# Four-layer graph network with eight-head attention over sixteen 512-node graphs

A Trainium2 kernel in raw Bass, and a series of changes to it. Each change is traced through the code, then its result is given.

The kernel runs four graph layers, each followed by a row normalisation into `X`: a two-step propagation, an eight-head attention layer, and two adjacency-product layers. Large products split an operand into a float16 high part, mostly taken by the scalar engine, and a low part, mostly taken by the vector engine as a difference. In the attention layer every compute engine walks the same slot schedule: `slot` calls each operation at its lag, unit operations before tile operations, over a first pass of 32 slots, a `Fori` over the remaining graphs and a tail. The eight PSUM banks have fixed roles there, with `bO` being bank 5 and `bY` bank 7. Only counting semaphores order the engines, each wait naming how many increments must already have happened.

## The inputs

The reference program's inputs, by name, type and shape:

~~~text
x: float32 [16, 512, 64]
adj: float32 [512, 512]
L0_gnn_net_params: float32 [8192]
L1_gnn_Wh: float32 [8, 64, 128]
L1_gnn_bh: float32 [8, 128]
L1_gnn_W_out: float32 [1024, 64]
L1_gnn_b_out: float32 [64]
L2_gnn_weight: float32 [320, 64]
L2_gnn_bias: float32 [64]
L3_gnn_weight_self: float32 [64, 64]
L3_gnn_weight_neighbor: float32 [64, 64]
L3_gnn_bias: float32 [64]
~~~

## The kernel

This version passes the check below.

~~~python
from contextlib import ExitStack
import concourse.bass as bass
from concourse import mybir
ALU = mybir.AluOpType
ACT = mybir.ActivationFunctionType
F32 = mybir.dt.float32
F16 = mybir.dt.float16
BF16 = mybir.dt.bfloat16
AX = mybir.AxisListType.X
P = 128
B = 16
N = 512
F = 64
NB = N // P
H = 8
D = 128
PAIRS = B // 2
COLS = B * F
EPS = 1e-5
SLOPE = 0.01
NEG = -1e16
S_SCALE = 2.0 ** -6
P_SCALE = 2.0 ** 4
H_SCALE = 2.0 ** -3
Q_SCALE = 2.0 ** -4
ARENA = 38912
SEMAPHORES = """
    ld_adj ld_x ld_w ld_b stored
    zeroed consts bd_sum bd_ready wo wd adjx
    at_ps at_hi at_lo wt_ps wt_sb g_ps g_hi g_lo
    xt_ps xt_sb proj_ps q_hi q_done f_done am_ps am_ev xb q1_hi q1_lo
    r_ready mean_sum mean_neg cen sq var_sum var_eps sd rs x_ready
    xd xvh xvl pt_ps u_hi u_lo h2_hi xhh xll
    y_ps y_hi y_lo s_ps s_max s_neg s_exp s_rec s_norm t_ps p_hi p_lo
    av_ps u_sb o_ps bhs c_small c_sb c_hi c_lo h2_ps h2_sb
    pm_cols pm_rows xh2 xl2 xv2h xv2l no_ps g2 lr
"""
L_SCORE = 8
L_EXP = 10
L_NORM = 11
L_TR = 13
U_PREP = 0
U_PROJ = 4
U_AV = 19
U_EVAC = 20
U_OUT = 23
U_CAT = 24
U_SPLIT = 25
U_H2 = 28
U_H2E = 29
TAIL = 32
T_RING = 4
P_RING = 8
V_RING = 8
HEAD_SLOTS = NB * H
def build(nc, x, adj, net, wh, bh, w_out, b_out, w2, b2, w_self, w_nb, b3, out):
    with ExitStack() as ctx:
        def sb(name, shape, dt):
            return ctx.enter_context(nc.sbuf_tensor(name, shape, dt))
        X = sb("X", [P, NB, COLS], F32)
        ADJX = sb("ADJX", [P, NB, N], F32)
        MASK = sb("MASK", [P, NB, N], BF16)
        ATh = sb("ATh", [P, NB, N], F16)
        ATl = sb("ATl", [P, NB, N], F16)
        BD = sb("BD", [P, 7, P], F32)
        ident = sb("ident", [P, P], F32)
        identb = sb("identb", [P, P], BF16)
        IIh = sb("IIh", [P, P], F16)
        II = sb("II", [P, P], F32)
        IIs = sb("IIs", [P, F], F32)
        bout = sb("bout", [P, F], F32)
        bias2 = sb("bias2", [P, F], F32)
        bias3 = sb("bias3", [P, F], F32)
        bhT = sb("bhT", [P, H], F32)
        bhP = sb("bhP", [P, H], F32)
        bhS = sb("bhS", [P, H], F32)
        GS = sb("GS", [P, H, P], F16)
        Wa = sb("Wa", [P, H, D], F16)
        Wb = sb("Wb", [P, H, D], F16)
        WO = sb("WO", [P, H, P], F16)
        stat = sb("stat", [P, 2, 8, B], F32)
        mx = sb("mx", [P, V_RING], F32)
        negm = sb("negm", [P, V_RING], F32)
        rsum = sb("rsum", [P, V_RING], F32)
        rinv = sb("rinv", [P, V_RING], F32)
        arena = sb("arena", [P, ARENA], F32)
        top = [0]
        def part(words, dt=F32):
            a = arena[:, top[0]:top[0] + words]
            top[0] += words
            assert top[0] <= ARENA, top[0]
            return a if dt == F32 else a.bitcast(dt)
        ADJ = part(NB * N).rearrange("p (i m) -> p i m", i=NB)
        WRAW = part(9 * F).rearrange("p (k f) -> p k f", k=9)
        WH2 = part(H * D).rearrange("p (h d) -> p h d", h=H)
        WT = part(H * P).rearrange("p (h d) -> p h d", h=H)
        WOR = part(H * F).rearrange("p (h d) -> p h d", h=H)
        tmpw = part(2 * F).rearrange("p (k f) -> p k f", k=2)
        Qh = part(NB * COLS, F16).rearrange("p (s j c) -> p s j c", s=2, j=NB)
        Ql = part(NB * COLS, F16).rearrange("p (s j c) -> p s j c", s=2, j=NB)
        XT = part(2 * N).rearrange("p (e n) -> p e n", e=2)
        Z = part(NB * COLS).rearrange("p (i c) -> p i c", i=NB)
        F1 = Z
        XB = part(NB * COLS).rearrange("p (i c) -> p i c", i=NB)
        EV = part(2 * COLS).rearrange("p (e c) -> p e c", e=2)
        R = part(2 * COLS).rearrange("p (e c) -> p e c", e=2)
        CEN = part(2 * COLS).rearrange("p (e c) -> p e c", e=2)
        SQ = part(COLS)
        top[0] = 0
        XHH = part(B * N // 2, F16).rearrange("p (b n) -> p b n", b=B)
        G2 = arena[:, 0:NB * COLS].rearrange("p (i c) -> p i c", i=NB)
        XLL = part(B * N // 2, F16).rearrange("p (b n) -> p b n", b=B)
        XV = part(B * N // 2, F16).rearrange("p (b j c) -> p b j c", b=B, j=NB)
        PH = part(N * NB, F16).rearrange("p (e j n) -> p e j n", e=2, j=NB)
        PL = part(N * NB, F16).rearrange("p (e j n) -> p e j n", e=2, j=NB)
        H2h = part(B * N // 2, F16).rearrange("p (b n) -> p b n", b=B)
        H2l = part(B * N // 2, F16).rearrange("p (b n) -> p b n", b=B)
        PR = part(P_RING * N).rearrange("p (r m) -> p r m", r=P_RING)
        TS = part(T_RING * N).rearrange("p (r m) -> p r m", r=T_RING)
        US = part(2 * N).rearrange("p (e n) -> p e n", e=2)
        UA = part(N, F16).rearrange("p (e n) -> p e n", e=2)
        UB = part(N, F16).rearrange("p (e n) -> p e n", e=2)
        CS = part(N)
        C32 = part(N)
        CH = part(N, F16).rearrange("p (e n) -> p e n", e=2)
        CL = part(N, F16).rearrange("p (e n) -> p e n", e=2)
        YS = part(N, F16).rearrange("p (e n) -> p e n", e=2)
        XD = part(N).rearrange("p (i c) -> p i c", i=NB)
        XHH2 = part(N, F16).rearrange("p (e n) -> p e n", e=2)
        XLL2 = part(N, F16).rearrange("p (e n) -> p e n", e=2)
        PS = ctx.enter_context(nc.psum_tensor("PS", [P, 8, N], F32))
        bS = [PS[:, 0, :], PS[:, 1, :]]
        bT = [PS[:, 2, :], PS[:, 3, :]]
        bU, bO, bH, bY = PS[:, 4, :], PS[:, 5, :], PS[:, 6, :], PS[:, 7, :]
        S = {name: ctx.enter_context(nc.semaphore(name)) for name in SEMAPHORES.split()}
        def wait(eng, name, value):
            if isinstance(value, int) and value <= 0:
                return
            eng.wait_ge(S[name], value)
            if eng is nc.gpsimd and not isinstance(value, int):
                eng.nop(nofuse=True)
        block = ctx.enter_context(nc.Block())
        class At:
            def __init__(self, phase, it):
                self.heads = phase == "heads"
                self.it = it
                self.base = HEAD_SLOTS * it if self.heads else 2 * NB * it + HEAD_SLOTS * B
                self.ubase = H * it if self.heads else 2 * it + H * B
            def graph(self, u):
                return self.it + u // H if self.heads else 2 * self.it + u
        def slot(s, at, tile_ops, unit_ops, low, high):
            for op, lag in unit_ops:
                if (s - lag) % NB == 0 and low <= s - lag < high:
                    op(at, (s - lag) // NB)
            for op, lag in tile_ops:
                if low <= s - lag < high:
                    op(at, s - lag)
        def attention(eng, tile_ops, head_ops, out_ops):
            far = 1 << 20
            for s in range(HEAD_SLOTS):
                slot(s, At("heads", 0), tile_ops, head_ops, 0, far)
            with eng.Fori(1, B) as it:
                for s in range(HEAD_SLOTS):
                    slot(s, At("heads", it), tile_ops, head_ops, -far, far)
            for s in range(TAIL):
                slot(s, At("heads", B), tile_ops, head_ops, -far, 0)
                slot(s, At("out", 0), tile_ops, out_ops, 0, far)
            with eng.Fori(TAIL // (2 * NB), B // 2) as it:
                for s in range(2 * NB):
                    slot(s, At("out", it), tile_ops, out_ops, -far, far)
            for s in range(TAIL):
                slot(s, At("out", B // 2), tile_ops, out_ops, -far, 0)
        @block.sync
        def _(sp):
            sp.dma_start(ADJ, adj.rearrange("(i p) m -> p i m", p=P)).then_inc(S["ld_adj"], 16)
            for i in range(NB):
                sp.dma_start(X[:, i, :].rearrange("p (b f) -> p b f", b=B),
                             x.rearrange("b (i p) f -> i p b f", p=P)[i]).then_inc(S["ld_x"], 16)
            for half in (0, 1):
                rows = slice(F * half, F * half + F)
                sp.dma_start(WRAW[rows, 0:2, :], net.rearrange("(l f g) -> f l g", f=F, g=F)).then_inc(S["ld_w"], 16)
                sp.dma_start(WRAW[rows, 2:7, :], w2.rearrange("(k f) o -> f k o", f=F)).then_inc(S["ld_w"], 16)
                sp.dma_start(WRAW[rows, 7, :], w_self).then_inc(S["ld_w"], 16)
                sp.dma_start(WRAW[rows, 8, :], w_nb).then_inc(S["ld_w"], 16)
                sp.dma_start(WH2[rows, :, :], wh.rearrange("h c d -> c h d")).then_inc(S["ld_w"], 16)
            sp.dma_start(WOR, w_out.rearrange("(h d) o -> d h o", d=D)).then_inc(S["ld_w"], 16)
            sp.dma_start(bhT[:, :], bh.rearrange("h d -> d h"), allow_slow_non_contiguous=True).then_inc(S["ld_b"], 16)
            for dst, src in ((bout, b_out), (bias2, b2), (bias3, b3)):
                sp.dma_start(dst[:, :], src.rearrange("(a f) -> a f", a=1).broadcast_to([P, F])).then_inc(S["ld_b"], 16)
            for i in range(NB):
                sp.wait_ge(S["x_ready"], 3 * NB + i + 1)
                sp.dma_start(out.rearrange("b (i p) f -> i p b f", p=P)[i],
                             X[:, i, :].rearrange("p (b f) -> p b f", b=B)).then_inc(S["stored"], 16)
            sp.wait_ge(S["stored"], 16 * NB)
        LD_W = 11 * 16
        LD_B = 4 * 16
        PROJ = [[0], [1], [2, 3, 4], [6, 5]]
        FB = [[6, 7], [0, 1]]
        A_OF_P = [0, 1, 2, 4]
        QSET = [0, 1, 0, 1, 0]
        HALF = COLS // 2
        def cols(p):
            return slice(P * p, P * p + P)
        def halfc(c):
            return slice(HALF * c, HALF * c + HALF)
        def blocks(bank):
            return PS[:, bank, :].rearrange("p (i c) -> p i c", i=NB)
        def groups(ap):
            return ap.rearrange("p (b f) -> p b f", b=B)
        @block.gpsimd
        def _(pool):
            pool.memset(ident[:, :], 0.0).then_inc(S["zeroed"], 1)
            pool.memset(II[:, :], 0.0).then_inc(S["zeroed"], 1)
            pool.memset(BD[:, :, :], 0.0).then_inc(S["zeroed"], 1)
            pool.wait_ge(S["zeroed"], 3)
            pool.affine_select(out=ident[:, :], in_=ident[:, :], compare_op=ALU.not_equal, fill=1.0,
                               base=0, pattern=[[-1, P]], channel_multiplier=1).then_inc(S["consts"], 1)
            for k, base in enumerate((0, F, -F)):
                pool.wait_ge(S["consts"], 1 + k)
                pool.affine_select(out=II[:, :], in_=II[:, :], compare_op=ALU.not_equal, fill=1.0,
                                   base=base, pattern=[[-1, P]], channel_multiplier=1).then_inc(S["consts"], 1)
            pool.wait_ge(S["consts"], 4)
            pool.tensor_copy(identb[:, :], ident[:, :]).then_inc(S["consts"], 1)
            pool.tensor_copy(IIh[:, :], II[:, :]).then_inc(S["consts"], 1)
            pool.tensor_scalar(IIs[:, :], II[:, 0:F], 1.0 / (P_SCALE * H_SCALE), None, ALU.mult).then_inc(S["consts"], 1)
            pool.wait_ge(S["ld_w"], LD_W)
            pool.tensor_copy(WO[:, :, 0:F], WOR).then_inc(S["wo"], 1)
            pool.wait_ge(S["wo"], 1)
            pool.tensor_tensor(WO[:, :, F:P], WOR, WO[:, :, 0:F], ALU.subtract).then_inc(S["wo"], 1)
            pool.tensor_copy(Wa[:, :, :], WH2).then_inc(S["wd"], 1)
            pool.tensor_copy(Wb[:, :, :], WH2).then_inc(S["wd"], 1)
            pool.wait_ge(S["wd"], 2)
            pool.tensor_tensor(Wb[F:P, :, :], WH2[F:P], Wa[F:P, :, :], ALU.subtract).then_inc(S["wd"], 1)
            pool.wait_ge(S["wd"], 3)
            def centre(ln):
                for i in range(NB):
                    n = NB * ln + i
                    pool.wait_ge(S["mean_sum"], n + 1)
                    pool.tensor_scalar(stat[:, i % 2, 1, :], stat[:, i % 2, 0, :], -1.0 / F, None, ALU.mult)\
                        .then_inc(S["mean_neg"], 1)
                    pool.wait_ge(S["mean_neg"], n + 1)
                    wait(pool, "x_ready", n - 1)
                    pool.tensor_tensor(groups(CEN[:, i % 2, :]), groups(R[:, i % 2, :]),
                                       stat[:, i % 2, 1, :].unsqueeze(2).broadcast_to([P, B, F]), ALU.add)\
                        .then_inc(S["cen"], 1)
            centre(0)
            pool.wait_ge(S["x_ready"], NB)
            def twice(at, u):
                if u % H == 0:
                    b = at.graph(u)
                    wait(pool, "pt_ps", b)
                    wait(pool, "xvl", b)
                    for half in (0, 1):
                        pool.tensor_copy(XD[:, :, F * half:F * half + F],
                                         X[:, :, :].rearrange("p i (b f) -> p b i f", b=B)[:, b]).then_inc(S["xd"], 1)
            def values(at, u):
                if u % H == 0:
                    b = at.graph(u)
                    wait(pool, "xd", 2 * b + 2)
                    pool.tensor_copy(XV[:, b, :, 0:F], XD[:, :, 0:F]).then_inc(S["xvh"], 1)
                    wait(pool, "xvh", b + 1)
                    pool.tensor_tensor(XV[:, b, :, F:P], XD[:, :, 0:F], XV[:, b, :, 0:F], ALU.subtract)\
                        .then_inc(S["xvl"], 1)
            def negate(at, l):
                k = at.base + l
                wait(pool, "s_exp", k - V_RING + 1)
                wait(pool, "s_max", k + 1)
                r = l % V_RING
                pool.tensor_scalar(negm[:, r:r + 1], mx[:, r:r + 1], -1.0, None, ALU.mult).then_inc(S["s_neg"], 1)
            def norm(at, l):
                wait(pool, "s_rec", at.base + l + 1)
                r = l % V_RING
                pool.tensor_scalar(PR[:, l % P_RING, :], PR[:, l % P_RING, :], rinv[:, r:r + 1], P_SCALE,
                                   ALU.mult, ALU.mult).then_inc(S["s_norm"], 1)
            def split_cat(at, u):
                wait(pool, "c_hi", at.ubase + u + 1)
                pool.tensor_tensor(CL[:, u % 2, :], C32, CH[:, u % 2, :], ALU.subtract).then_inc(S["c_lo"], 1)
            attention(pool, [(norm, L_NORM), (negate, L_SCORE)],
                      [(twice, U_PREP), (values, U_PREP + 2), (split_cat, U_SPLIT)], [])
            centre(1)
            for s, bias in ((2, bias2), (3, bias3)):
                pool.wait_ge(S["ld_b"], LD_B)
                pool.wait_ge(S["x_ready"], NB * s)
                for i in range(NB):
                    pool.tensor_tensor(groups(XB[:, i, :]), groups(X[:, i, :]),
                                       bias[:, :].unsqueeze(1).broadcast_to([P, B, F]), ALU.add).then_inc(S["xb"], 1)
                centre(s)
        @block.scalar
        def _(act):
            for j in range(NB):
                act.wait_ge(S["at_ps"], j + 1)
                act.activation(ATh[:, j, :], PS[:, j, :], ACT.Copy).then_inc(S["at_hi"], 1)
            for q in range(2):
                act.wait_ge(S["wt_ps"], q + 1)
                act.activation(WT[:, 4 * q:4 * q + 4, :], blocks(4 + q), ACT.Copy).then_inc(S["wt_sb"], 1)
            for q in range(2):
                act.wait_ge(S["g_ps"], q + 1)
                act.activation(GS[:, 4 * q:4 * q + 4, :], blocks(6 + q), ACT.Copy, scale=S_SCALE).then_inc(S["g_hi"], 1)
            def p_stage(s):
                def take_xt(p):
                    n = PAIRS * s + p
                    act.wait_ge(S["xt_ps"], n + 1)
                    wait(act, "proj_ps", n - 1)
                    act.activation(XT[:, n % 2, :], PS[:, 2 + n % 2, :], ACT.Copy).then_inc(S["xt_sb"], 1)
                take_xt(0)
                for p in range(PAIRS):
                    n = PAIRS * s + p
                    if p + 1 < PAIRS:
                        take_xt(p + 1)
                    act.wait_ge(S["proj_ps"], n + 1)
                    act.activation(Qh[:, QSET[A_OF_P[s]], :, cols(p)], blocks(4 + n % 2), ACT.Copy).then_inc(S["q_hi"], 1)
            def spread(ln, before):
                for i in range(NB + 1):
                    if i < NB:
                        before(i)
                    if i:
                        n = NB * ln + i - 1
                        e = (i - 1) % 2
                        act.wait_ge(S["cen"], n + 1)
                        wait(act, "var_sum", n)
                        act.activation(SQ, CEN[:, e, :], ACT.Square).then_inc(S["sq"], 1)
                        act.wait_ge(S["var_eps"], n + 1)
                        act.activation(stat[:, e, 4, :], stat[:, e, 3, :], ACT.Sqrt).then_inc(S["sd"], 1)
            p_stage(0)
            for i in range(NB):
                for c in (0, 1):
                    act.wait_ge(S["am_ps"], 2 * i + c + 1)
                    act.activation(Z[:, i, halfc(c)], PS[:, c, :], ACT.Relu, scale=1.0 / Q_SCALE).then_inc(S["am_ev"], 1)
            p_stage(1)
            def relu_out(i):
                wait(act, "r_ready", i - 1)
                for c in (0, 1):
                    act.wait_ge(S["am_ps"], 8 + 2 * i + c + 1)
                    act.activation(EV[:, i % 2, halfc(c)], PS[:, c, :], ACT.Relu, scale=1.0 / Q_SCALE).then_inc(S["am_ev"], 1)
            spread(0, relu_out)
            act.wait_ge(S["ld_b"], LD_B)
            act.activation(bhS[:, :], bhT[:, :], ACT.Copy, scale=SLOPE * P_SCALE).then_inc(S["bhs"], 1)
            act.activation(bhP[:, :], bhT[:, :], ACT.Copy, scale=P_SCALE).then_inc(S["bhs"], 1)
            act.wait_ge(S["bhs"], 2)
            def columns_high(at, u):
                if u % H == 0:
                    b = at.graph(u)
                    wait(act, "pt_ps", b + 1)
                    act.activation(XHH[:, b, :], bO, ACT.Copy).then_inc(S["xhh"], 1)
            def exps(at, l):
                k = at.base + l
                wait(act, "t_ps", k - P_RING + 1)
                wait(act, "s_rec", k - V_RING + 1)
                wait(act, "s_neg", k + 1)
                r = l % V_RING
                act.activation(PR[:, l % P_RING, :], TS[:, l % T_RING, :], ACT.Exp, bias=negm[:, r:r + 1],
                               accum_out=rsum[:, r:r + 1]).then_inc(S["s_exp"], 1)
            def probs_high(at, l):
                k = at.base + l
                u, i = l // NB, l % NB
                wait(act, "av_ps", at.ubase + u - 1)
                wait(act, "t_ps", k + 1)
                act.activation(PH[:, u % 2, :, P * i:P * i + P], blocks(2 + l % 2), ACT.Copy).then_inc(S["p_hi"], 1)
            def left_high(at, u):
                g = at.ubase + u
                wait(act, "s_ps", at.base + NB * (u - 1))
                wait(act, "y_ps", g + 1)
                act.activation(YS[:, u % 2, :], bY, ACT.Copy).then_inc(S["y_hi"], 1)
            def take_u(at, u):
                g = at.ubase + u
                wait(act, "o_ps", g - 1)
                wait(act, "av_ps", g + 1)
                act.activation(UA[:, u % 2, :], bU, ACT.Copy).then_inc(S["u_hi"], 1)
            def cat_small(at, u):
                g = at.ubase + u
                h = u % H
                wait(act, "c_sb", g)
                wait(act, "o_ps", g + 1)
                act.activation(CS, bO, ACT.Identity, bias=bhS[:, h:h + 1], scale=SLOPE).then_inc(S["c_small"], 1)
            def cat_high(at, u):
                g = at.ubase + u
                wait(act, "h2_ps", g - 1)
                wait(act, "c_sb", g + 1)
                act.activation(CH[:, u % 2, :], C32, ACT.Copy).then_inc(S["c_hi"], 1)
            def keep_h2(at, u):
                if u % H == H - 1:
                    b = at.graph(u)
                    wait(act, "h2_ps", at.ubase + u + 1)
                    act.activation(H2h[:, b, :], bH, ACT.Copy, scale=H_SCALE / P_SCALE).then_inc(S["h2_hi"], 1)
            def h2_high(at, u):
                b = at.graph(u)
                wait(act, "s_ps", at.base + NB * (u - 1))
                wait(act, "pm_cols", b + 1)
                act.activation(YS[:, u % 2, :], bY, ACT.Copy).then_inc(S["y_hi"], 1)
                act.activation(XHH2[:, u % 2, :], bY, ACT.Copy).then_inc(S["xh2"], 1)
            def h2_rows_high(at, u):
                b = at.graph(u)
                wait(act, "av_ps", H * b + H)
                wait(act, "pm_rows", b + 1)
                act.activation(XV[:, b, :, 0:F], blocks(7)[:, :, 0:F], ACT.Copy).then_inc(S["xv2h"], 1)
            attention(act, [(probs_high, L_TR), (exps, L_EXP)],
                      [(columns_high, U_PREP + 1), (left_high, U_PROJ + 1), (take_u, U_EVAC), (cat_small, U_CAT), (cat_high, U_SPLIT), (keep_h2, U_H2E)],
                      [(h2_high, U_PROJ + 2), (h2_rows_high, U_PROJ + 4)])
            spread(1, lambda i: None)
            p_stage(2)
            for i in range(NB):
                act.wait_ge(S["am_ev"], 16 + 2 * i + 2)
                act.activation(Qh[:, 1, i, :], F1[:, i, :], ACT.Copy, scale=Q_SCALE).then_inc(S["q1_hi"], 1)
            spread(2, lambda i: None)
            p_stage(3)
            spread(3, lambda i: None)
        @block.vector
        def _(dve):
            dve.wait_ge(S["ld_adj"], 16)
            dve.tensor_scalar(MASK[:, :, :], ADJ, 0.0, NEG * S_SCALE, ALU.is_equal, ALU.mult).then_inc(S["adjx"], 1)
            dve.scalar_tensor_tensor(ADJX[:, :, :], ADJ, 0.0, ADJ, ALU.is_equal, ALU.add).then_inc(S["adjx"], 1)
            dve.wait_ge(S["adjx"], 2)
            dve.tensor_scalar(ADJX[:, :, :], ADJX[:, :, :], 1.0 / S_SCALE, None, ALU.mult).then_inc(S["adjx"], 1)
            dve.wait_ge(S["ld_w"], LD_W)
            dve.wait_ge(S["zeroed"], 3)
            dve.tensor_tensor(tmpw[:, 0, :], WRAW[:, 4, :], WRAW[:, 6, :], ALU.add).then_inc(S["bd_sum"], 1)
            dve.tensor_tensor(tmpw[:, 1, :], WRAW[:, 3, :], WRAW[:, 5, :], ALU.add).then_inc(S["bd_sum"], 1)
            dve.wait_ge(S["bd_sum"], 2)
            for half in (0, 1):
                r = slice(F * half, F * half + F)
                for k, src, scale in ((0, WRAW[r, 0, :], Q_SCALE), (1, WRAW[r, 1, :], Q_SCALE),
                                      (2, tmpw[r, 0, :], 2.0 * Q_SCALE), (3, tmpw[r, 1, :], 1.0),
                                      (5, WRAW[r, 7, :], 1.0), (6, WRAW[r, 8, :], Q_SCALE)):
                    dve.tensor_scalar(BD[r, k, r], src, scale, None, ALU.mult).then_inc(S["bd_ready"], 1)
                dve.tensor_tensor(BD[r, 4, r], WRAW[r, 2, :], tmpw[r, 0, :], ALU.subtract).then_inc(S["bd_ready"], 1)
            for j in range(NB):
                dve.wait_ge(S["at_hi"], j + 1)
                dve.tensor_tensor(ATl[:, j, :], PS[:, j, :], ATh[:, j, :], ALU.subtract).then_inc(S["at_lo"], 1)
            for q in range(2):
                dve.wait_ge(S["g_hi"], q + 1)
                dve.scalar_tensor_tensor(GS[F:P, 4 * q:4 * q + 4, :], blocks(6 + q)[F:P], S_SCALE,
                                         GS[F:P, 4 * q:4 * q + 4, :], ALU.mult, ALU.subtract).then_inc(S["g_lo"], 1)
            def p_stage(s):
                for p in range(PAIRS):
                    n = PAIRS * s + p
                    dve.wait_ge(S["proj_ps"], n + 1)
                    if s == 2:
                        dve.tensor_copy(F1[:, :, cols(p)], blocks(FB[0][n % 2])).then_inc(S["f_done"], 1)
                    if s >= 2:
                        dve.wait_ge(S["xb"], NB * (s - 1))
                        dve.tensor_tensor(XB[:, :, cols(p)], blocks(FB[len(PROJ[s]) - 2][n % 2]),
                                          XB[:, :, cols(p)], ALU.add).then_inc(S["f_done"], 1)
                    dve.wait_ge(S["q_hi"], n + 1)
                    a = QSET[A_OF_P[s]]
                    dve.tensor_tensor(Ql[:, a, :, cols(p)], blocks(4 + n % 2), Qh[:, a, :, cols(p)],
                                      ALU.subtract).then_inc(S["q_done"], 1)
            def norm_rows(ln, before):
                for i in range(NB + 1):
                    if i < NB:
                        n = NB * ln + i
                        e = i % 2
                        wait(dve, "cen", n - 1)
                        before(i)
                        dve.wait_ge(S["r_ready"], n + 1)
                        dve.reduce_sum(stat[:, e, 0, :], groups(R[:, e, :]), AX).then_inc(S["mean_sum"], 1)
                    if i:
                        n = NB * ln + i - 1
                        e = (i - 1) % 2
                        st = lambda k: stat[:, e, k, :]
                        dve.wait_ge(S["sq"], n + 1)
                        dve.reduce_sum(st(2), groups(SQ), AX).then_inc(S["var_sum"], 1)
                        dve.wait_ge(S["var_sum"], n + 1)
                        dve.tensor_scalar(st(3), st(2), 1.0 / F, EPS, ALU.mult, ALU.add).then_inc(S["var_eps"], 1)
                        dve.wait_ge(S["sd"], n + 1)
                        dve.reciprocal(st(5), st(4)).then_inc(S["rs"], 1)
                        dve.wait_ge(S["rs"], 4 * n + 1)
                        dve.tensor_tensor(st(6), st(5), st(5), ALU.mult).then_inc(S["rs"], 1)
                        dve.wait_ge(S["rs"], 4 * n + 2)
                        dve.scalar_tensor_tensor(st(6), st(6), -0.5, st(3), ALU.mult, ALU.mult).then_inc(S["rs"], 1)
                        dve.wait_ge(S["rs"], 4 * n + 3)
                        dve.scalar_tensor_tensor(st(7), st(6), 1.5, st(5), ALU.add, ALU.mult).then_inc(S["rs"], 1)
                        dve.wait_ge(S["rs"], 4 * n + 4)
                        dve.tensor_tensor(groups(X[:, i - 1, :]), groups(CEN[:, e, :]),
                                          st(7).unsqueeze(2).broadcast_to([P, B, F]), ALU.mult).then_inc(S["x_ready"], 1)
            p_stage(0)
            p_stage(1)
            def l0_sum(i):
                dve.wait_ge(S["am_ev"], 8 + 2 * i + 2)
                dve.tensor_tensor(R[:, i % 2, :], EV[:, i % 2, :], X[:, i, :], ALU.add).then_inc(S["r_ready"], 1)
            norm_rows(0, l0_sum)
            def columns_low(at, u):
                if u % H == 0:
                    b = at.graph(u)
                    wait(dve, "xhh", b + 1)
                    dve.tensor_tensor(XLL[:, b, :], bO, XHH[:, b, :], ALU.subtract).then_inc(S["xll"], 1)
            def scale_max(at, l):
                k = at.base + l
                wait(dve, "s_exp", k - T_RING + 1)
                wait(dve, "s_neg", k - V_RING + 1)
                wait(dve, "s_ps", k + 1)
                dve.nop(nofuse=True)
                r = l % V_RING
                dve.tensor_tensor_reduce(out=TS[:, l % T_RING, :], in0=bS[l % 2], in1=ADJX[:, l % NB, :],
                                         scale=1.0, scalar=-3.0e38, op0=ALU.mult, op1=ALU.max,
                                         accum_out=mx[:, r:r + 1]).then_inc(S["s_max"], 1)
            def recip(at, l):
                k = at.base + l
                wait(dve, "s_norm", k - V_RING + 1)
                wait(dve, "s_exp", k + 1)
                r = l % V_RING
                dve.reciprocal(rinv[:, r:r + 1], rsum[:, r:r + 1]).then_inc(S["s_rec"], 1)
            def probs_low(at, l):
                u, i = l // NB, l % NB
                wait(dve, "p_hi", at.base + l + 1)
                dve.tensor_tensor(PL[:, u % 2, :, P * i:P * i + P], blocks(2 + l % 2),
                                  PH[:, u % 2, :, P * i:P * i + P], ALU.subtract).then_inc(S["p_lo"], 1)
            def left_low(at, u):
                wait(dve, "y_hi", at.ubase + u + 1)
                dve.tensor_tensor(YS[F:P, u % 2, :], bY[F:P], YS[F:P, u % 2, :], ALU.subtract).then_inc(S["y_lo"], 1)
            def take_u(at, u):
                g = at.ubase + u
                wait(dve, "o_ps", g - 1)
                wait(dve, "u_hi", g + 1)
                dve.tensor_tensor(UB[0:F, u % 2, :], bU[0:F], UA[0:F, u % 2, :], ALU.subtract).then_inc(S["u_lo"], 1)
                dve.tensor_copy(UB[F:P, u % 2, :], UA[0:F, u % 2, :]).then_inc(S["u_sb"], 1)
            def keep_h2(at, u):
                if u % H == H - 1:
                    b = at.graph(u)
                    wait(dve, "h2_hi", b + 1)
                    dve.scalar_tensor_tensor(H2l[:, b, :], bH, H_SCALE / P_SCALE, H2h[:, b, :],
                                             ALU.mult, ALU.subtract).then_inc(S["h2_sb"], 1)
            def take_out_u(at, u):
                wait(dve, "no_ps", at.graph(u) - 1)
                wait(dve, "av_ps", at.ubase + u + 1)
                dve.tensor_copy(US[:, u % 2, :], bU).then_inc(S["u_sb"], 1)
            def cat(at, u):
                g = at.ubase + u
                h = u % H
                wait(dve, "c_lo", g)
                wait(dve, "c_small", g + 1)
                dve.scalar_tensor_tensor(C32, bO, bhP[:, h:h + 1], CS, ALU.add, ALU.max).then_inc(S["c_sb"], 1)
            def h2_low(at, u):
                b = at.graph(u)
                wait(dve, "xh2", b + 1)
                left_low(at, u)
                dve.tensor_tensor(XLL2[:, u % 2, :], bY, XHH2[:, u % 2, :], ALU.subtract).then_inc(S["xl2"], 1)
            def h2_rows_low(at, u):
                b = at.graph(u)
                wait(dve, "xv2h", b + 1)
                dve.tensor_tensor(XV[:, b, :, F:P], blocks(7)[:, :, F:P], XV[:, b, :, 0:F],
                                  ALU.subtract).then_inc(S["xv2l"], 1)
            def take_out(at, u):
                b = at.graph(u)
                wait(dve, "no_ps", b + 1)
                dve.tensor_tensor(G2.rearrange("p i (b f) -> p b i f", b=B)[:, b],
                                  bO[:, 0:NB * F].rearrange("p (i f) -> p i f", i=NB),
                                  bout[:, :].unsqueeze(1).broadcast_to([P, NB, F]), ALU.add).then_inc(S["g2"], 1)
            attention(dve, [(scale_max, L_SCORE), (recip, L_NORM), (probs_low, L_TR)],
                      [(columns_low, U_PREP + 2), (left_low, U_PROJ + 2), (take_u, U_EVAC), (cat, U_CAT),
                       (keep_h2, U_H2E)],
                      [(h2_low, U_PROJ + 2), (h2_rows_low, U_PROJ + 4), (take_out_u, U_EVAC), (take_out, U_CAT)])
            def l1_sum(i):
                dve.scalar_tensor_tensor(EV[:, i % 2, :], G2[:, i, :], SLOPE, G2[:, i, :], ALU.mult, ALU.max)\
                    .then_inc(S["lr"], 1)
                dve.wait_ge(S["lr"], i + 1)
                dve.tensor_tensor(R[:, i % 2, :], EV[:, i % 2, :], X[:, i, :], ALU.add).then_inc(S["r_ready"], 1)
            dve.wait_ge(S["ld_b"], LD_B)
            dve.wait_ge(S["g2"], B)
            norm_rows(1, l1_sum)
            p_stage(2)
            for i in range(NB):
                for c in (0, 1):
                    dve.wait_ge(S["am_ps"], 16 + 2 * i + c + 1)
                    dve.scalar_tensor_tensor(F1[:, i, halfc(c)], PS[:, c, :], 1.0 / Q_SCALE, F1[:, i, halfc(c)],
                                             ALU.mult, ALU.add).then_inc(S["am_ev"], 1)
                if i:
                    dve.wait_ge(S["q1_hi"], i)
                    dve.scalar_tensor_tensor(Ql[:, 1, i - 1, :], F1[:, i - 1, :], Q_SCALE, Qh[:, 1, i - 1, :],
                                             ALU.mult, ALU.subtract).then_inc(S["q1_lo"], 1)
            dve.wait_ge(S["q1_hi"], NB)
            dve.scalar_tensor_tensor(Ql[:, 1, NB - 1, :], F1[:, NB - 1, :], Q_SCALE, Qh[:, 1, NB - 1, :],
                                     ALU.mult, ALU.subtract).then_inc(S["q1_lo"], 1)
            def sum_of(a):
                def sum_rows(i):
                    for c in (0, 1):
                        dve.wait_ge(S["am_ps"], 8 * a + 2 * i + c + 1)
                        ins = dve.scalar_tensor_tensor(R[:, i % 2, halfc(c)], PS[:, c, :], 1.0 / Q_SCALE,
                                                       XB[:, i, halfc(c)], ALU.mult, ALU.add)
                        ins.then_inc(S["am_ev"], 1)
                    dve.wait_ge(S["am_ev"], 8 * a + 2 * i + 2)
                    dve.engine_nop().then_inc(S["r_ready"], 1)
                return sum_rows
            norm_rows(2, sum_of(3))
            p_stage(3)
            norm_rows(3, sum_of(4))
        @block.tensor
        def _(pe):
            pe.wait_ge(S["ld_adj"], 16)
            pe.wait_ge(S["consts"], 7)
            for j in range(NB):
                for i in range(NB):
                    last = pe.transpose(PS[:, j, P * i:P * i + P], ADJ[:, i, P * j:P * j + P], ident[:, :])
                last.then_inc(S["at_ps"], 1)
            pe.wait_ge(S["ld_w"], LD_W)
            for q in range(2):
                for k in range(4):
                    last = pe.transpose(blocks(4 + q)[:, k, :], WH2[:, 4 * q + k, :], ident[:, :])
                last.then_inc(S["wt_ps"], 1)
            for q in range(2):
                pe.wait_ge(S["wt_sb"], q + 1)
                for k in range(4):
                    last = pe.matmul(blocks(6 + q)[:, k, :], WT[:, 4 * q + k, :], WT[:, 4 * q + k, :],
                                     start=True, stop=True)
                last.then_inc(S["g_ps"], 1)
            pe.wait_ge(S["at_lo"], NB)
            pe.wait_ge(S["wt_sb"], 2)
            pe.wait_ge(S["bd_ready"], 14)
            def p_stage(s):
                src = Z if s == 1 else X
                def turn(p):
                    n = PAIRS * s + p
                    wait(pe, "xt_sb", n - 1)
                    for i in range(NB):
                        last = pe.transpose(blocks(2 + n % 2)[:, i, :], src[:, i, cols(p)], ident[:, :])
                    last.then_inc(S["xt_ps"], 1)
                turn(0)
                for p in range(PAIRS):
                    n = PAIRS * s + p
                    if p + 1 < PAIRS:
                        turn(p + 1)
                    pe.wait_ge(S["xt_sb"], n + 1)
                    wait(pe, "q_done", n - 1)
                    for k, w in enumerate(PROJ[s]):
                        bank = 4 + n % 2 if k == 0 else FB[k - 1][n % 2]
                        for i in range(NB):
                            last = pe.matmul(blocks(bank)[:, i, :], XT[:, n % 2, P * i:P * i + P], BD[:, w, :],
                                             start=True, stop=True)
                    last.then_inc(S["proj_ps"], 1)
            def a_stage(a):
                q = QSET[a]
                def rows(i, m, first):
                    for c in (0, 1):
                        if not first:
                            pe.wait_ge(S["am_ev"], m + c - 1)
                        for k in range(3 * NB):
                            j, way = k % NB, k // NB
                            left = ATl if way == 2 else ATh
                            right = Ql if way == 1 else Qh
                            last = pe.matmul(PS[:, c, :], left[:, j, bass.ds(P * i, P)], right[:, q, j, halfc(c)],
                                             start=(k == 0), stop=(k == 3 * NB - 1))
                        last.then_inc(S["am_ps"], 1)
                rows(0, 8 * a, a == 0)
                with pe.Fori(1, NB) as i:
                    rows(i, 8 * a + 2 * i, False)
            pe.wait_ge(S["ld_x"], 16 * NB)
            p_stage(0)
            pe.wait_ge(S["q_done"], PAIRS)
            a_stage(0)
            pe.wait_ge(S["am_ev"], 8)
            p_stage(1)
            pe.wait_ge(S["q_done"], 2 * PAIRS)
            a_stage(1)
            pe.wait_ge(S["g_lo"], 2)
            pe.wait_ge(S["wo"], 2)
            pe.wait_ge(S["wd"], 3)
            pe.wait_ge(S["adjx"], 3)
            def columns(at, u):
                if u % H == 0:
                    b = at.graph(u)
                    wait(pe, "c_sb", at.ubase + u - 5)
                    wait(pe, "xd", 2 * b + 2)
                    for i in range(NB):
                        last = pe.transpose(blocks(5)[:, i, :], XD[:, i, :], ident[:, :])
                    last.then_inc(S["pt_ps"], 1)
            def scores(at, l):
                k = at.base + l
                u, i = l // NB, l % NB
                if at.heads:
                    wait(pe, "y_lo", at.ubase + u + 1)
                    hi, lo = XHH[:, at.graph(u), :], XLL[:, at.graph(u), :]
                else:
                    wait(pe, "y_lo", at.ubase + u + 1)
                    wait(pe, "xl2", at.graph(u) + 1)
                    hi, lo = XHH2[:, u % 2, :], XLL2[:, u % 2, :]
                wait(pe, "s_max", k - 1)
                pe.matmul(bS[l % 2], identb[:, :], MASK[:, i, :], start=True, stop=False)
                pe.matmul(bS[l % 2], YS[:, u % 2, P * i:P * i + P], hi, start=False, stop=False)
                pe.matmul(bS[l % 2], YS[:, u % 2, P * i:P * i + P], lo, start=False, stop=True)\
                    .then_inc(S["s_ps"], 1)
            def turn_probs(at, l):
                k = at.base + l
                wait(pe, "p_lo", k - 1)
                wait(pe, "s_norm", k + 1)
                for j in range(NB):
                    last = pe.transpose(blocks(2 + l % 2)[:, j, :], PR[:, l % P_RING, P * j:P * j + P], ident[:, :])
                last.then_inc(S["t_ps"], 1)
            def left_proj(at, u):
                g = at.ubase + u
                wait(pe, "y_lo", g)
                wait(pe, "xll", at.graph(u) + 1)
                pe.matmul(bY, GS[:, u % H, :], XHH[:, at.graph(u), :], start=True, stop=False)
                pe.matmul(bY, GS[:, u % H, :], XLL[:, at.graph(u), :], start=False, stop=True).then_inc(S["y_ps"], 1)
            def times_values(at, u):
                g = at.ubase + u
                wait(pe, "u_sb", g)
                wait(pe, "xvl" if at.heads else "xv2l", at.graph(u) + 1)
                wait(pe, "p_lo", at.base + NB * u + NB)
                for j in range(NB):
                    v = XV[:, at.graph(u), j, :]
                    pe.matmul(bU, v, PH[:, u % 2, j, :], start=(j == 0), stop=False)
                    last = pe.matmul(bU, v, PL[:, u % 2, j, :], start=False, stop=(j == NB - 1))
                last.then_inc(S["av_ps"], 1)
            def head_out(at, u):
                g = at.ubase + u
                wait(pe, "c_sb", g)
                if u == -5 and at.it is not B:
                    wait(pe, "xll", at.graph(u) + 2)
                wait(pe, "u_sb", g + 1)
                pe.matmul(bO, Wa[:, u % H, :], UA[:, u % 2, :], start=True, stop=False)
                pe.matmul(bO, Wb[:, u % H, :], UB[:, u % 2, :], start=False, stop=True).then_inc(S["o_ps"], 1)
            def add_h2(at, u):
                h = u % H
                if h == 0:
                    wait(pe, "h2_sb", at.graph(u))
                wait(pe, "c_lo", at.ubase + u + 1)
                pe.matmul(bH, WO[:, h, :], CH[:, u % 2, :], start=(h == 0), stop=False)
                pe.matmul(bH, WO[:, h, :], CL[:, u % 2, :], start=False, stop=(h == H - 1)).then_inc(S["h2_ps"], 1)
            def sum_h2(at, u):
                b = at.graph(u)
                wait(pe, "h2_sb", b + 1)
                wait(pe, "y_lo", H * B)
                wait(pe, "xv2l", b)
                pe.matmul(bY, IIh[:, :], H2h[:, b, :], start=True, stop=False)
                pe.matmul(bY, IIh[:, :], H2l[:, b, :], start=False, stop=True).then_inc(S["pm_cols"], 1)
            def sum_h2_rows(at, u):
                b = at.graph(u)
                wait(pe, "xl2", b + 1)
                for i in range(NB):
                    pe.matmul(blocks(7)[:, i, :], H2h[:, b, P * i:P * i + P], IIh[:, :], start=True, stop=False)
                    last = pe.matmul(blocks(7)[:, i, :], H2l[:, b, P * i:P * i + P], IIh[:, :],
                                     start=False, stop=True)
                last.then_inc(S["pm_rows"], 1)
            def rows_out(at, u):
                b = at.graph(u)
                wait(pe, "c_sb", H * B)
                wait(pe, "g2", b)
                wait(pe, "u_sb", at.ubase + u + 1)
                for i in range(NB):
                    last = pe.matmul(bO[:, F * i:F * i + F], US[:, u % 2, P * i:P * i + P], IIs[:, :],
                                     start=True, stop=True)
                last.then_inc(S["no_ps"], 1)
            attention(pe, [(scores, L_SCORE), (turn_probs, L_TR)],
                      [(columns, U_PREP + 1), (left_proj, U_PROJ), (times_values, U_AV), (head_out, U_OUT), (add_h2, U_H2)],
                      [(sum_h2, U_PROJ + 1), (sum_h2_rows, U_PROJ + 3), (times_values, U_AV), (rows_out, U_OUT)])
            pe.wait_ge(S["x_ready"], 2 * NB)
            p_stage(2)
            pe.wait_ge(S["q_done"], 3 * PAIRS)
            a_stage(2)
            pe.wait_ge(S["q1_lo"], NB)
            a_stage(3)
            pe.wait_ge(S["x_ready"], 3 * NB)
            p_stage(3)
            pe.wait_ge(S["q_done"], 4 * PAIRS)
            a_stage(4)
_INS = ["x", "adj", "L0_gnn_net_params", "L1_gnn_Wh", "L1_gnn_bh", "L1_gnn_W_out", "L1_gnn_b_out",
        "L2_gnn_weight", "L2_gnn_bias", "L3_gnn_weight_self", "L3_gnn_weight_neighbor", "L3_gnn_bias"]
def kernel(**inputs):
    import numpy as _np
    import concourse.bacc as _bacc
    from concourse import mybir as _mybir
    from concourse.bass_utils import run_bass_kernel_spmd as _run
    nc = _bacc.Bacc("TRN2", target_bir_lowering=False, num_devices=1)
    arrays, args = {}, []
    for name in _INS:
        a = _np.ascontiguousarray(inputs[name])
        arrays[f"in_{name}_dram"] = a
        args.append(nc.dram_tensor(f"in_{name}_dram", a.shape, _mybir.dt.from_np(a.dtype), kind="ExternalInput").ap())
    args.append(nc.dram_tensor("out_0_dram", (B, N, F), _mybir.dt.float32, kind="ExternalOutput").ap())
    build(nc, *args)
    r = _run(nc, [arrays], core_ids=[0])
    return r.results[0]["out_0_dram"]
~~~

## The check

Each version is built for the chip and then run in the instruction-level simulator with its race detector on. The run must end, and the outputs must be finite and agree with the reference within bounds. A version can fail by a data race (a PSUM bank conflict among them), a semaphore race, a deadlock, NaN or inf, wrong values, a read of memory that it has not written, or a refusal by the build. The simulator fills memory that was never written with NaN and refuses most reads of bytes that still belong to an earlier tile.

## Change 1, to the kernel above

~~~diff
--- before.py
+++ after.py
@@ -43,11 +43,11 @@
 U_PROJ = 4
 U_AV = 19
 U_EVAC = 20
-U_OUT = 23
-U_CAT = 24
-U_SPLIT = 25
-U_H2 = 28
-U_H2E = 29
+U_OUT = 22
+U_CAT = 23
+U_SPLIT = 24
+U_H2 = 26
+U_H2E = 27
 TAIL = 32
 T_RING = 4
 P_RING = 8
@@ -341,7 +341,7 @@
                 if u % H == 0:
                     b = at.graph(u)
                     wait(act, "pt_ps", b + 1)
-                    act.activation(XHH[:, b, :], bO, ACT.Copy).then_inc(S["xhh"], 1)
+                    act.activation(XHH[:, b, :], bY, ACT.Copy).then_inc(S["xhh"], 1)
             def exps(at, l):
                 k = at.base + l
                 wait(act, "t_ps", k - P_RING + 1)
@@ -394,7 +394,7 @@
                 wait(act, "pm_rows", b + 1)
                 act.activation(XV[:, b, :, 0:F], blocks(7)[:, :, 0:F], ACT.Copy).then_inc(S["xv2h"], 1)
             attention(act, [(probs_high, L_TR), (exps, L_EXP)],
-                      [(columns_high, U_PREP + 1), (left_high, U_PROJ + 1), (take_u, U_EVAC), (cat_small, U_CAT), (cat_high, U_SPLIT), (keep_h2, U_H2E)],
+                      [(columns_high, U_PREP + 2), (left_high, U_PROJ + 1), (take_u, U_EVAC), (cat_small, U_CAT), (cat_high, U_SPLIT), (keep_h2, U_H2E)],
                       [(h2_high, U_PROJ + 2), (h2_rows_high, U_PROJ + 4)])
             spread(1, lambda i: None)
             p_stage(2)
@@ -482,7 +482,7 @@
                 if u % H == 0:
                     b = at.graph(u)
                     wait(dve, "xhh", b + 1)
-                    dve.tensor_tensor(XLL[:, b, :], bO, XHH[:, b, :], ALU.subtract).then_inc(S["xll"], 1)
+                    dve.tensor_tensor(XLL[:, b, :], bY, XHH[:, b, :], ALU.subtract).then_inc(S["xll"], 1)
             def scale_max(at, l):
                 k = at.base + l
                 wait(dve, "s_exp", k - T_RING + 1)
@@ -546,7 +546,7 @@
                                   bO[:, 0:NB * F].rearrange("p (i f) -> p i f", i=NB),
                                   bout[:, :].unsqueeze(1).broadcast_to([P, NB, F]), ALU.add).then_inc(S["g2"], 1)
             attention(dve, [(scale_max, L_SCORE), (recip, L_NORM), (probs_low, L_TR)],
-                      [(columns_low, U_PREP + 2), (left_low, U_PROJ + 2), (take_u, U_EVAC), (cat, U_CAT),
+                      [(columns_low, U_PREP + 3), (left_low, U_PROJ + 2), (take_u, U_EVAC), (cat, U_CAT),
                        (keep_h2, U_H2E)],
                       [(h2_low, U_PROJ + 2), (h2_rows_low, U_PROJ + 4), (take_out_u, U_EVAC), (take_out, U_CAT)])
             def l1_sum(i):
@@ -657,10 +657,10 @@
             def columns(at, u):
                 if u % H == 0:
                     b = at.graph(u)
-                    wait(pe, "c_sb", at.ubase + u - 5)
+                    wait(pe, "y_lo", at.ubase + u - 1)
                     wait(pe, "xd", 2 * b + 2)
                     for i in range(NB):
-                        last = pe.transpose(blocks(5)[:, i, :], XD[:, i, :], ident[:, :])
+                        last = pe.transpose(blocks(7)[:, i, :], XD[:, i, :], ident[:, :])
                     last.then_inc(S["pt_ps"], 1)
             def scores(at, l):
                 k = at.base + l
@@ -703,8 +703,6 @@
             def head_out(at, u):
                 g = at.ubase + u
                 wait(pe, "c_sb", g)
-                if u == -5 and at.it is not B:
-                    wait(pe, "xll", at.graph(u) + 2)
                 wait(pe, "u_sb", g + 1)
                 pe.matmul(bO, Wa[:, u % H, :], UA[:, u % 2, :], start=True, stop=False)
                 pe.matmul(bO, Wb[:, u % H, :], UB[:, u % 2, :], start=False, stop=True).then_inc(S["o_ps"], 1)
~~~

This change shortens the lags from `U_OUT` to `U_H2E`, moves the `columns` transposes and their two readers from `bO` to `bY`, runs those readers one slot later, and drops `head_out`'s `xll` wait. Two things are to be checked: whether `left_proj`'s waits protect `bY` until `columns_low` has read it, and whether `columns`' `y_lo` wait covers the last `left_proj` issued before it.

`columns_low` reads `bY`, adds 1 to `xll`, and itself waits for `xhh` at `b + 1`, so it follows `columns_high`. On the tensor queue `columns` runs at slot 1 of the 32-slot body, and the next writer of `bY` is `left_proj` with `u = 0` at slot 4. That call issues `wait(pe, "xll", at.graph(u) + 1)` before its first matmul. Both readers are done by then, so this place holds.

`left_proj` for unit g stands at slot 4 + 4g, counted from the start. Unit 7 is at slot 32; `columns` for graph 1 is at slot 33. Eight units, 0 to 7, have then been issued. `columns` waits for `y_lo` at `at.ubase + u - 1` = 8 + 0 - 1 = 7, and each `left_low` adds one, so only units 0 to 6 are covered.

`left_high` for unit 7 stands at scalar slot 33 and may still be reading bank 7. The `xd` wait concerns gpsimd copies and does not order it. The Trainium skill's page "PSUM — Partial Sum Buffer" states that a matmul write and a ScalarE read of one bank and quadrant collide. The transposes race with that read.

Verdict: it fails with a data race.

Result: the version failed with a data race.

~~~text
PsumBankConflict: PSUM bank conflict (core 0): PE WRITE(PS) and the earlier Activation READ(PS) both use PSUM bank 7, partitions 0-31, and nothing orders them: the earlier instruction is Activation instruction #128 and engine PE is only synchronized with Activation instructions through #121. Two engines may not access one 2048-byte PSUM bank within the same 32-partition quadrant at the same time, reads included and whether or not their bytes overlap (here partitions 0-127 on Activation and 0-127 on PE): the bank is one single-ported RAM per partition and the hardware does not arbitrate. On trn2 the NEFF runs to completion and NRT reports TRAINIUM_NC_ERROR_TYPE_PSUM_COLLISION (NRT_EXEC_COMPLETED_WITH_ERR, code 1004), a colliding read can return corrupted data and a colliding Activation or DVE write is mostly dropped; measured for every pairing of a PE write, an Activation read or write and a DVE read or write in one block, clean across quadrants and across banks. Order the two with a semaphore wait, or put them on different banks. (neuron-cc's scheduler fences such pairs, in a pass concourse does not run; Tile serializes the accesses to each PSUM bank.)
[cut]
~~~

## Change 2, to the kernel above

This one passes the check and is taken as given; some later changes start from it.

~~~diff
--- before.py
+++ after.py
@@ -43,11 +43,11 @@
 U_PROJ = 4
 U_AV = 19
 U_EVAC = 20
-U_OUT = 23
-U_CAT = 24
-U_SPLIT = 25
-U_H2 = 28
-U_H2E = 29
+U_OUT = 22
+U_CAT = 23
+U_SPLIT = 24
+U_H2 = 26
+U_H2E = 27
 TAIL = 32
 T_RING = 4
 P_RING = 8
@@ -341,7 +341,7 @@
                 if u % H == 0:
                     b = at.graph(u)
                     wait(act, "pt_ps", b + 1)
-                    act.activation(XHH[:, b, :], bO, ACT.Copy).then_inc(S["xhh"], 1)
+                    act.activation(XHH[:, b, :], bY, ACT.Copy).then_inc(S["xhh"], 1)
             def exps(at, l):
                 k = at.base + l
                 wait(act, "t_ps", k - P_RING + 1)
~~~

## Change 3, on top of change 2

~~~diff
--- before.py
+++ after.py
@@ -341,7 +341,7 @@
                 if u % H == 0:
                     b = at.graph(u)
                     wait(act, "pt_ps", b + 1)
-                    act.activation(XHH[:, b, :], bY, ACT.Copy).then_inc(S["xhh"], 1)
+                    act.activation(XHH[:, b, :], bO, ACT.Copy).then_inc(S["xhh"], 1)
             def exps(at, l):
                 k = at.base + l
                 wait(act, "t_ps", k - P_RING + 1)
@@ -394,7 +394,7 @@
                 wait(act, "pm_rows", b + 1)
                 act.activation(XV[:, b, :, 0:F], blocks(7)[:, :, 0:F], ACT.Copy).then_inc(S["xv2h"], 1)
             attention(act, [(probs_high, L_TR), (exps, L_EXP)],
-                      [(columns_high, U_PREP + 1), (left_high, U_PROJ + 1), (take_u, U_EVAC), (cat_small, U_CAT), (cat_high, U_SPLIT), (keep_h2, U_H2E)],
+                      [(columns_high, U_PREP + 2), (left_high, U_PROJ + 1), (take_u, U_EVAC), (cat_small, U_CAT), (cat_high, U_SPLIT), (keep_h2, U_H2E)],
                       [(h2_high, U_PROJ + 2), (h2_rows_high, U_PROJ + 4)])
             spread(1, lambda i: None)
             p_stage(2)
~~~

This change makes `columns_high` read `bO` again and schedules it one slot later, at `U_PREP + 2`, the lag at which `columns_low` runs. Two things are to be checked: whether `bO` keeps the `columns` transposes until `columns_high` and `columns_low` have both read them, and whether the scalar queue reaches `columns_high` without needing work queued on the tensor engine behind `head_out`'s `xll` wait.

`columns` for graph `b` = `it` writes `bO` in tensor slot 1. With lag 22, `head_out` with `u = -5` falls in slot 2 and is the next writer. Its `xll` wait is for `at.graph(u) + 2` = `it + 1`. `columns_low` supplies that increment after reading `bO`, and itself waits for `xhh` at `b + 1`, the increment of `columns_high`. Both reads therefore precede the overwrite. For graph 0 there is no `u = -5`; `left_proj` at slot 4 waits for `xll` at 1, and `head_out` comes at slot 22.

`columns_high` is first in the scalar list, so it opens scalar slot 2. Ahead of it in slot 1 stand `left_high` with `u = -1`, fed by tensor slot 0, `probs_high` with `l = -12`, fed by `turn_probs` in tensor slot 1, and `exps` with `l = -9`, whose scores were issued in the slot before the body. All of that tensor work is queued before `head_out`.

`columns_low` opens vector slot 2; the last `scale_max` before it, `l = -7`, takes scores from tensor slot 1. So `xll` reaches `it + 1` and `head_out` proceeds.

Verdict: it passes the check.

Result: the version passed the check.

## Change 4, on top of change 2

~~~diff
--- before.py
+++ after.py
@@ -341,7 +341,7 @@
                 if u % H == 0:
                     b = at.graph(u)
                     wait(act, "pt_ps", b + 1)
-                    act.activation(XHH[:, b, :], bY, ACT.Copy).then_inc(S["xhh"], 1)
+                    act.activation(XHH[:, b, :], bO, ACT.Copy).then_inc(S["xhh"], 1)
             def exps(at, l):
                 k = at.base + l
                 wait(act, "t_ps", k - P_RING + 1)
@@ -546,7 +546,7 @@
                                   bO[:, 0:NB * F].rearrange("p (i f) -> p i f", i=NB),
                                   bout[:, :].unsqueeze(1).broadcast_to([P, NB, F]), ALU.add).then_inc(S["g2"], 1)
             attention(dve, [(scale_max, L_SCORE), (recip, L_NORM), (probs_low, L_TR)],
-                      [(columns_low, U_PREP + 2), (left_low, U_PROJ + 2), (take_u, U_EVAC), (cat, U_CAT),
+                      [(columns_low, U_PREP + 3), (left_low, U_PROJ + 2), (take_u, U_EVAC), (cat, U_CAT),
                        (keep_h2, U_H2E)],
                       [(h2_low, U_PROJ + 2), (h2_rows_low, U_PROJ + 4), (take_out_u, U_EVAC), (take_out, U_CAT)])
             def l1_sum(i):
~~~

This change returns `columns_high` to reading `bO` and schedules `columns_low` one slot later, at `U_PREP + 3`. Two things are to be checked: whether the vector queue reaches `columns_low` without a `scale_max` needing `scores` that the tensor queue holds behind `head_out`'s `xll` wait, and whether `columns_low` precedes in the vector queue the `cat` whose `bO` input needs that `head_out`.

In tensor slot 2 of the loop body, the unit operation `head_out` with `u = -5` comes before the tile operation `scores` with `l = -6`. In the loop's first pass, `it` = 1, `head_out` waits for `xll` at `at.graph(u) + 2` = 2. Only graph 0's `columns_low` has run, so `xll` is 1. Graph 1's `columns_low` now stands in vector slot 3.

To get there the vector queue must pass `scale_max` of slot 2, `l = -6`, k = 32 - 6 = 26, which waits for `s_ps` at 27. Tensor slots through slot 1 issued tiles 0 to 25, so `s_ps` is 26. The missing increment belongs to the `scores` behind `head_out`, and the Trainium skill's page "TensorE: Matmul & The Clock Gate" states that matmuls start in program order. `scale_max` needs `scores`, `scores` needs `head_out` to pass, `head_out` needs `columns_low`, and `columns_low` is queued behind `scale_max`.

`cat` with `u = -5` has lag 23 and also falls in vector slot 3, but `columns_low` is listed first, so that order holds. Neither is reached: the kernel deadlocks.

Verdict: it deadlocks.

Result: the version deadlocked.

~~~text
DeadlockException: Deadlock detected!
simulate(): machine quiescent with 6 timeline(s) still parked — deadlock:
  Core 0: DVE waits for PE, PE waits for DVE.
  The program has branches, so an instruction said to be still to come may never run.
  Core 0: DVE is stuck at I-3009 (EventSemaphore, just before kernel.py:493): s_ps (Sem153) is 26 and must be >= 27. PE I-5394 (Matmult, kernel.py:678) adds 1 on each pass of its loop, and PE is stuck in that loop at I-5439; 79 more instructions would add to it.
  Core 0: PE is stuck at I-5439 (RegisterAlu, just before kernel.py:709): xll (Sem149) is 1 and must be >= 2. DVE I-3023 (TensorTensor, kernel.py:485) would add 1, but comes 9 instructions after I-3009, where DVE is stuck.
[cut]
~~~

## Change 5, on top of change 3

~~~diff
--- before.py
+++ after.py
@@ -394,7 +394,7 @@
                 wait(act, "pm_rows", b + 1)
                 act.activation(XV[:, b, :, 0:F], blocks(7)[:, :, 0:F], ACT.Copy).then_inc(S["xv2h"], 1)
             attention(act, [(probs_high, L_TR), (exps, L_EXP)],
-                      [(columns_high, U_PREP + 2), (left_high, U_PROJ + 1), (take_u, U_EVAC), (cat_small, U_CAT), (cat_high, U_SPLIT), (keep_h2, U_H2E)],
+                      [(columns_high, U_PREP + 1), (left_high, U_PROJ + 1), (take_u, U_EVAC), (cat_small, U_CAT), (cat_high, U_SPLIT), (keep_h2, U_H2E)],
                       [(h2_high, U_PROJ + 2), (h2_rows_high, U_PROJ + 4)])
             spread(1, lambda i: None)
             p_stage(2)
~~~

This change moves `columns_high` one slot earlier, back to `U_PREP + 1`, leaving the shortened lags from `U_OUT` to `U_H2E` in place. Two things are to be checked: whether `columns`' `c_sb` wait at `at.ubase + u - 5` covers the last `head_out` issued before it, and whether the `u == -5` condition still selects the first `head_out` that overwrites `bO` after `columns`.

`head_out` for unit g stands at tensor slot 22 + 4g, counted from the start, and `columns` of pass `it` at slot 32·`it` + 1. The last unit before it is 8·`it` - 6, at slot 32·`it` - 2. `columns` waits for `c_sb` at `at.ubase + u - 5` = 8·`it` - 5, and each `cat` adds one, so units 0 to 8·`it` - 6 are covered. In pass 1 that is 3, for units 0 to 2. `cat` reads `bO` itself and waits for `c_small`, so `cat_small` has read it too. In pass 0 no `head_out` has been issued and `wait` returns on -5.

Slot 2 gives (2 - 22) / 4 = -5, so `u == -5` is the `head_out` directly after `columns` at slot 1. It waits for `xll` at `it + 1`, added by `columns_low` after `columns_high`'s `xhh`.

That wait can be met: `columns_high` opens scalar slot 1 on `pt_ps` from tensor slot 1, and `columns_low` opens vector slot 2, after `probs_low` and `scale_max` work fed by tensor slot 1. The tail with `it` equal to `B` calls no `columns`, so skipping the wait there exposes nothing.

Verdict: it passes the check.

Result: the version passed the check.
